# A change to a kernel

A Trainium2 kernel in Tile for eight cores. Each change is traced through the code before it is run; then its result is given, and at the end why.

## The inputs

From the reference program:

~~~python
kernel_name = 'mk_xattn_seq_d1_seqx_r2_ee4a18'
~~~

The reference program's inputs, by name, type and shape, before any split over the cores:

~~~text
x: bfloat16 [32, 512, 512]
ctx_1024: bfloat16 [32, 77, 512]
L0_xattn_norm_w: bfloat16 [512]
L0_xattn_Wq: bfloat16 [512, 512]
L0_xattn_Wkv: bfloat16 [1024, 512]
L0_xattn_Wo: bfloat16 [512, 512]
~~~

## The kernel

This version passes the check below.

~~~python
import numpy as np
import concourse.bass as bass
import concourse.tile as tile
from concourse import mybir
from concourse.libnrt import (
    PhysicalAddress,
    get_dma_mask_from_physical,
    logical_to_physical_core_id,
)
BF = mybir.dt.bfloat16
F32 = mybir.dt.float32
ALU = mybir.AluOpType
ACT = mybir.ActivationFunctionType
ET = mybir.EngineType
NB = 4
T = 512
D = 512
S = 77
H = 16
HD = 32
G = 4
SCALE = 1.0 / float(np.sqrt(HD))
EPS = 1e-6
def input_shard_spec():
    return {}
def _tables():
    half = HD // 2
    inv = 1.0 / 10000.0 ** (np.arange(half, dtype=np.float64) / half)
    freq = np.concatenate([inv, inv])
    fr = np.tile(freq, 4)
    c = np.arange(T)
    t = 4 * (c % 128) + c // 128
    ang = fr[:, None] * t[None, :]
    kk = np.arange(S)
    angk = fr[:, None] * kk[None, :]
    R = np.zeros((HD, HD))
    for d in range(half):
        R[d, d + half] = -1.0
        R[d + half, d] = 1.0
    Rb = np.kron(np.eye(4), R)
    cols = [
        np.eye(128),
        Rb.T,
        Rb,
        np.ones((128, 32)),
        np.cos(angk),
        np.sin(angk),
        np.cos(ang),
        np.sin(ang),
    ]
    return np.concatenate(cols, axis=1).astype(np.float32)
def kernel(tc: tile.TileContext, ins: dict, outs: list) -> None:
    nc = tc.nc
    x, ctx = ins["x"], ins["ctx_1024"]
    nw, wq, wkv, wo = (ins["L0_xattn_" + n] for n in ("norm_w", "Wq", "Wkv", "Wo"))
    out = outs[0]
    import ml_dtypes
    tab_np = _tables().astype(ml_dtypes.bfloat16)
    tab_d = nc.inline_tensor(tab_np, name="rope_tables")
    NT = tab_np.shape[1]
    pid = nc.sync.partition_id()
    from contextlib import ExitStack
    with ExitStack() as st:
        const = st.enter_context(tc.sbuf_pool(name="const", bufs=1))
        work = st.enter_context(tc.sbuf_pool(name="work", bufs=2))
        ps_s = st.enter_context(tc.psum_pool(name="ps_s", bufs=1))
        ps = st.enter_context(tc.psum_pool(name="ps", bufs=1))
        recv = const.tile([128, 7, NB, 4 * D], BF, name="recv")
        NK = 416 + 2 * S
        tab = const.tile([128, NK], BF, name="tab")
        tabq = const.tile([128, 2 * T], BF, name="tabq")
        ident = tab[:, 0:128]
        RbT = tab[:, 128:256]
        ones = tab[:, 384:416]
        cosk = tab[:, 416 : 416 + S]
        sink = tab[:, 416 + S : 416 + 2 * S]
        cosq = tabq[:, 0:T]
        sinq = tabq[:, T : 2 * T]
        x_sb = const.tile([128, NB, 4, D], BF, name="x_sb")
        ctx_sb = work.tile([S, NB, D], BF, name="ctx_sb", bufs=1)
        nw_sb = const.tile([128, 4], BF, name="nw_sb")
        nwf = const.tile([128, 4], F32, name="nwf")
        ss = const.tile([128, NB, 4], F32, name="ss")
        rr = const.tile([128, NB, 4], F32, name="rr")
        warm = const.tile([128, T], BF, name="warm")
        mhalf = const.tile([128, 4], F32, name="mhalf")
        ctxT = [const.tile([128, 4, S], BF, name=f"ctxT{i}") for i in range(NB)]
        K1 = [const.tile([128, G, S], BF, name=f"K1_{i}") for i in range(NB)]
        K2 = [const.tile([128, G, S], BF, name=f"K2_{i}") for i in range(NB)]
        V = [const.tile([S, D], BF, name=f"V{b}") for b in range(NB)]
        wT = {n: const.tile([128, 4, D], BF, name="w" + n) for n in "kqvo"}
        raw = {}
        wsrc = {"k": wkv[0:D, :], "q": wq, "v": wkv[D : 2 * D, :], "o": wo}
        def load_w(eng, nm):
            raw[nm] = work.tile([128, 4, D], BF, name="raw", bufs=2)
            eng.dma_start(out=raw[nm][:], in_=wsrc[nm].rearrange("(n p) d -> p n d", p=128))
        def load_x(b, th=None):
            js = slice(0, 4) if th is None else slice(2 * th, 2 * th + 2)
            nc.sync.dma_start(
                out=x_sb[:, b, js, :],
                in_=x[bass.ds(pid * NB + b, 1)].rearrange("o (p j) d -> p (o j) d", j=4)[:, js, :],
            )
        nc.scalar.dma_start(out=tab[:], in_=tab_d[:, 0:NK])
        load_w(nc.scalar, "k")
        with nc.allow_non_contiguous_dma(reason="512 norm weights"):
            nc.scalar.dma_start(out=nw_sb[:], in_=nw.rearrange("(k p) -> p k", p=128))
        nc.sync.dma_start(
            out=ctx_sb[:],
            in_=ctx[bass.ds(pid * NB, NB)].rearrange("b s d -> s b d"),
        )
        load_x(0, 0)
        load_w(nc.sync, "q")
        nc.sync.dma_start(out=tabq[:], in_=tab_d[:, NK : NK + 2 * T])
        load_x(0, 1)
        va, ac = nc.vector, nc.scalar
        rot = ["m0", "m1", "m2", "m3"]
        cnt = [0]
        lim = [4]
        def bank(shape, dt):
            t = ps.tile(shape, dt, name=rot[cnt[0] % lim[0]])
            cnt[0] += 1
            return t
        def copy(eng, o_, i_):
            if eng is nc.scalar:
                eng.copy(out=o_, in_=i_)
            else:
                eng.tensor_copy(out=o_, in_=i_)
        def w_trans(nm, k, eng):
            pt = bank([128, D], BF)
            for n in range(4):
                nc.tensor.transpose(pt[:, n * 128 : (n + 1) * 128], raw[nm][:, n, k * 128 : (k + 1) * 128], ident)
            if nm == "q":
                if eng is nc.scalar:
                    nc.scalar.activation(out=wT[nm][:, k, :], in_=pt[:], func=ACT.Copy, scale=nwf[:, k : k + 1])
                else:
                    nc.vector.tensor_scalar(out=wT[nm][:, k, :], in0=pt[:], scalar1=nwf[:, k : k + 1], scalar2=None, op0=ALU.mult)
            else:
                copy(eng, wT[nm][:, k, :], pt[:])
        def ctx_trans(b, eng):
            pt = bank([128, 4, 128], BF)
            for k in range(4):
                nc.tensor.transpose(pt[:, k, 0:S], ctx_sb[:, b, k * 128 : (k + 1) * 128], ident[0:S, 0:S])
            copy(eng, ctxT[b][:], pt[:, :, 0:S])
        KB, RB = {}, {}
        def key_mm(b, eng):
            pk = bank([128, G, S], F32)
            for g in range(G):
                for k in range(4):
                    nc.tensor.matmul(pk[:, g, :], lhsT=wT["k"][:, k, g * 128 : (g + 1) * 128], rhs=ctxT[b][:, k, :], start=k == 0, stop=k == 3)
            KB[b] = work.tile([128, G, S], BF, name="kb")
            copy(eng, KB[b][:], pk[:])
        def key_rot(b, eng):
            pr = bank([128, G, S], F32)
            nc.tensor.matmul(pr[:], lhsT=RbT, rhs=KB[b][:], start=True, stop=True)
            RB[b] = work.tile([128, G, S], BF, name="rb")
            copy(eng, RB[b][:], pr[:])
        def key_rope(b, e):
            kb, rb = KB[b], RB[b]
            ta = work.tile([128, G, S], BF, name="kta")
            tb = work.tile([128, G, S], BF, name="ktb")
            cb, sb = (t.unsqueeze(1).to_broadcast([128, G, S]) for t in (cosk, sink))
            mul, add, sub = ALU.mult, ALU.add, ALU.subtract
            e.tensor_tensor(out=K1[b][:], in0=kb[:], in1=cb, op=mul)
            e.tensor_tensor(out=K2[b][:], in0=kb[:], in1=sb, op=mul)
            e.tensor_tensor(out=ta[:], in0=rb[:], in1=sb, op=mul)
            e.tensor_tensor(out=tb[:], in0=rb[:], in1=cb, op=mul)
            e.tensor_tensor(out=K1[b][:], in0=K1[b][:], in1=ta[:], op=add)
            e.tensor_tensor(out=K2[b][:], in0=K2[b][:], in1=tb[:], op=sub)
        def values(b, eng):
            pv = bank([S, D], F32)
            for k in range(4):
                nc.tensor.matmul(pv[:], lhsT=ctxT[b][:, k, :], rhs=wT["v"][:, k, :], start=k == 0, stop=k == 3)
            copy(eng, V[b][:], pv[:])
        def square(b, j, eng):
            if eng is nc.scalar:
                junk = work.tile([128, D], BF, name="junkA", bufs=1)
                eng.activation(out=junk[:], in_=x_sb[:, b, j, :], func=ACT.Square, accum_out=ss[:, b, j : j + 1])
            elif eng is nc.gpsimd:
                junk = work.tile([128, D], F32, name="junkP", bufs=1)
                eng.tensor_tensor(out=junk[:], in0=x_sb[:, b, j, :], in1=x_sb[:, b, j, :], op=ALU.mult)
                eng.tensor_reduce(out=ss[:, b, j : j + 1], in_=junk[:], axis=mybir.AxisListType.X, op=ALU.add)
            else:
                junk = work.tile([128, D], BF, name="junkV", bufs=1)
                eng.scalar_tensor_tensor(out=junk[:], in0=x_sb[:, b, j, :], scalar=1.0, in1=x_sb[:, b, j, :], op0=ALU.mult, op1=ALU.mult, accum_out=ss[:, b, j : j + 1])
        def rstat(b, th):
            js = slice(2 * th, 2 * th + 2)
            nc.gpsimd.tensor_scalar(out=rr[:, b, js], in0=ss[:, b, js], scalar1=1.0 / D, scalar2=EPS, op0=ALU.mult, op1=ALU.add)
            nc.gpsimd.tensor_tensor(out=rr[:, b, js], in0=rr[:, b, js], in1=mhalf[:, 0:2], op=ALU.pow)
        xT, oT, y, AB, PP, RD = {}, {}, {}, {}, {}, {}
        HT = T // 2
        XN = {}
        def x_norm(hb, jj):
            b, th = divmod(hb, 2)
            j = 2 * th + jj
            XN[hb, jj] = work.tile([128, D], BF, name="xn")
            nc.vector.tensor_scalar(out=XN[hb, jj][:], in0=x_sb[:, b, j, :], scalar1=rr[:, b, j : j + 1], scalar2=None, op0=ALU.mult)
        def x_trans(hb, jj, eng):
            b, th = divmod(hb, 2)
            j = 2 * th + jj
            if jj == 0:
                xT[hb] = work.tile([128, 4, HT], BF, name="xT")
            xn = XN.pop((hb, jj))
            pt = bank([128, 4, 128], BF)
            for k in range(4):
                nc.tensor.transpose(pt[:, k, :], xn[:, k * 128 : (k + 1) * 128], ident)
            copy(eng, xT[hb][:, :, jj * 128 : (jj + 1) * 128], pt[:])
        def q_proj(u):
            hb, gp = divmod(u, 2)
            th = hb % 2
            pq = bank([128, 2, HT], F32)
            for gg in range(2):
                g = 2 * gp + gg
                for k in range(4):
                    nc.tensor.matmul(pq[:, gg, :], lhsT=wT["q"][:, k, g * 128 : (g + 1) * 128], rhs=xT[hb][:, k, :], start=k == 0, stop=k == 3)
            A = work.tile([128, 2, HT], BF, name="A")
            B = work.tile([128, 2, HT], BF, name="B")
            for t_, tb in ((A, cosq), (B, sinq)):
                w = tb[:, th * HT : (th + 1) * HT].unsqueeze(1).to_broadcast([128, 2, HT])
                nc.vector.tensor_tensor(out=t_[:], in0=pq[:], in1=w, op=ALU.mult)
            AB[u] = (A, B)
        def scores(u):
            hb, gp = divmod(u, 2)
            b = hb // 2
            sc = ps_s.tile([S, 4, 2, HT], F32, name="sc")
            for gg in range(2):
                for Kx, Q, first in ((K1, AB[u][0], True), (K2, AB[u][1], False)):
                    for h in range(4):
                        r = slice(32 * h, 32 * h + 32)
                        nc.tensor.matmul(sc[:, h, gg, :], lhsT=Kx[b][r, 2 * gp + gg, :], rhs=Q[r, gg, :], start=first, stop=not first)
            P = work.tile([S, 4, 2, HT], BF, name="P")
            nc.scalar.activation(out=P[:], in_=sc[:], func=ACT.Exp, scale=SCALE)
            PP[u] = P
        def dennum(u):
            hb, gp = divmod(u, 2)
            b = hb // 2
            P = PP.pop(u)
            den = ps.tile([128, 2, HT], F32, name="m2")
            num = ps.tile([128, 2, HT], F32, name="m3")
            for h in range(4):
                r = slice(32 * h, 32 * h + 32)
                nc.tensor.matmul(den[r], lhsT=ones[0:S, :], rhs=P[:, h], start=True, stop=True, tile_position=(0, 32 * h))
            for gg in range(2):
                for h in range(4):
                    r = slice(32 * h, 32 * h + 32)
                    c0 = (2 * gp + gg) * 128 + 32 * h
                    nc.tensor.matmul(num[r, gg, :], lhsT=V[b][:, c0 : c0 + 32], rhs=P[:, h, gg, :], start=True, stop=True, tile_position=(0, 32 * h))
            nc.scalar.activation(out=den[:], in_=den[:], func=ACT.Ln)
            rden = work.tile([128, 2, HT], BF, name="rden")
            nc.scalar.activation(out=rden[:], in_=den[:], func=ACT.Exp, scale=-1.0)
            RD[u] = (num, rden)
        def o_mult(u):
            hb, gp = divmod(u, 2)
            if gp == 0:
                oT[hb] = work.tile([128, G, HT], BF, name="oT")
            num, rden = RD.pop(u)
            nc.vector.tensor_tensor(out=oT[hb][:, 2 * gp : 2 * gp + 2, :], in0=num[:], in1=rden[:], op=ALU.mult)
        PO = {}
        def w_mm(hb, jj, gs, new=True):
            if gs[0] == 0 and new:
                PO[hb, jj] = bank([128, D], F32)[:]
            for g in gs:
                nc.tensor.matmul(PO[hb, jj], lhsT=oT[hb][:, g, jj * 128 : (jj + 1) * 128], rhs=wT["o"][:, g, :], start=g == 0, stop=g == 3)
        def w_add(hb, jj):
            b, th = divmod(hb, 2)
            if jj == 0:
                y[hb] = work.tile([128, 2, D], BF, name="y")
            nc.vector.tensor_tensor(out=y[hb][:, jj, :], in0=PO.pop((hb, jj)), in1=x_sb[:, b, 2 * th + jj, :], op=ALU.add)
        def ship(cc, hb, jj, nj, slot):
            b, th = divmod(hb, 2)
            j0 = 2 * th + jj
            f = slice(j0 * D, (j0 + nj) * D)
            sems = cc.sems[2 * slot : 2 * slot + 2]
            def dst_rows(bb):
                return out[bb].rearrange("(p j) d -> p j d", j=4)[:, j0 : j0 + nj, :]
            for arm in tc.SwitchCoreId([ET.Pool, ET.SP], n=128):
                rank = arm.logical % 8
                base = arm.logical - rank
                if rank:
                    dst = logical_to_physical_core_id(base, arm.node_id_4)
                    pa = PhysicalAddress.from_phys(dst, node_id=arm.node_id_4)
                    cc.remote_dma(
                        recv[:, rank - 1, b, f],
                        y[hb][:, jj : jj + nj].rearrange("p j d -> p (j d)"),
                        remote_sem=sems[rank // 4],
                        pid=pa.pnc,
                        routing_id=pa.rid,
                        dma_engine_mask=get_dma_mask_from_physical(int(arm), dst),
                    )
                else:
                    if hb == 0:
                        cc.wait_entry_barrier(synchronizes=[recv[:]])
                    nc.sync.dma_start(out=dst_rows(b), in_=y[hb][:, jj : jj + nj])
                    for half in range(2):
                        rs = range(max(4 * half, 1), 4 * half + 4)
                        inc = 0
                        for r in rs:
                            src = logical_to_physical_core_id(base + r, arm.node_id_4)
                            inc += bin(get_dma_mask_from_physical(src, int(arm))).count("1")
                        cc.wait_inc(sems[half], inc, acquire=[recv[:, rs[0] - 1 : rs[-1], b, f]])
                        for r in rs:
                            nc.sync.dma_start(
                                out=dst_rows(r * NB + b),
                                in_=recv[:, r - 1, b, f].rearrange("p (j d) -> p j d", j=nj),
                            )
        def heat(n):
            for _ in range(n):
                nc.tensor.matmul(hot[:], lhsT=warm[:, 0:128], rhs=warm[:], start=True, stop=True)
        sqe = nc.scalar
        NH = 2 * NB
        NU = 2 * NH
        with tc.collective(replica_groups=[list(range(8))], shared_outs=[recv[:]], sems=2 * (NH + 1)) as cc, \
                tc.manual_schedule(engines={ET.PE, ET.Activation, ET.DVE, ET.Pool}):
            nc.vector.memset(warm[:], 0.0)
            nc.gpsimd.memset(mhalf[:], -0.5)
            nc.scalar.preload_act_table_set("natural_log_exp_and_others")
            hot = ps_s.tile([128, T], F32, name="sc")
            heat(9)
            for k in range(4):
                w_trans("k", k, (va, ac)[k % 2])
            ctx_trans(0, ac)
            load_w(nc.sync, "v")
            heat(2)
            key_mm(0, ac)
            square(0, 0, va)
            square(0, 1, ac)
            rstat(0, 0)
            key_rot(0, ac)
            nc.vector.tensor_copy(out=nwf[:], in_=nw_sb[:])
            heat(2)
            for k in range(4):
                w_trans("q", k, (va, ac)[k % 2])
            x_norm(0, 0)
            x_norm(0, 1)
            x_trans(0, 0, ac)
            x_trans(0, 1, va)
            load_x(1)
            load_w(nc.sync, "o")
            for b in range(2, NB):
                load_x(b)
            heat(1)
            key_rope(0, va)
            q_proj(0)
            square(0, 2, ac)
            square(0, 3, ac)
            rstat(0, 1)
            x_norm(1, 0)
            x_norm(1, 1)
            x_trans(1, 0, va)
            heat(3)
            lim[0] = 2
            for s in range(NU + 2):
                if 2 <= s < NU + 2:
                    o_mult(s - 2)
                if s < NU:
                    scores(s)
                if s == 0:
                    for k in range(4):
                        w_trans("v", k, va)
                if s + 1 < NU:
                    q_proj(s + 1)
                if s == 0:
                    values(0, va)
                if 1 <= s <= NU:
                    dennum(s - 1)
                if s + 3 < NU:
                    x_trans(*divmod(s + 3, 2), va)
                if s == 2:
                    for k in range(4):
                        w_trans("o", k, (va, ac)[k % 2])
                w = s - 3
                if 0 <= w < NU - 2:
                    hb, jj = divmod(w, 2)
                    w_mm(hb, jj, range(G))
                    w_add(hb, jj)
                    if jj:
                        ship(cc, hb, 0, 2, hb)
                if s % 4 == 1 and s < 12:
                    b = s // 4 + 1
                    ctx_trans(b, va)
                    key_mm(b, va)
                if s % 4 == 2 and s < 12:
                    b = s // 4 + 1
                    key_rot(b, va)
                if s % 4 == 3 and s < 12:
                    values(s // 4 + 1, va)
                for i in range(4, 16):
                    if s == max(i - 6, 0):
                        square(*divmod(i, 4), sqe)
                        if i % 2:
                            rstat(i // 4, i % 4 // 2)
                if s % 4 == 2 and s < 12:
                    key_rope(s // 4 + 1, nc.gpsimd)
                if s + 4 < NU:
                    x_norm(*divmod(s + 4, 2))
                if s == NU:
                    fin = ps_s.tile([128, 2, D], F32, name="sc")
                    for jj in range(2):
                        PO[NH - 1, jj] = fin[:, jj, :]
                        w_mm(NH - 1, jj, range(2), False)
                if s == NU + 1:
                    for jj in range(2):
                        w_mm(NH - 1, jj, range(2, G))
                        w_add(NH - 1, jj)
                        ship(cc, NH - 1, jj, 1, NH - 1 + jj)
~~~

## The check

Each version is built for the chip and then run in the instruction-level simulator with its race detector on. The run must end, and the outputs must be finite and agree with the reference within bounds. A version can fail by a data race, a semaphore race, a deadlock, NaN or inf, wrong values, a read of memory that it has not written, or a refusal by the build. The simulator fills memory that was never written with NaN and refuses most reads of bytes that still belong to an earlier tile. Tile gives a tile its slot at its first write; tiles of one tag take their slots in the order in which the code first writes them, while other ready work may be reordered; a deadlock over slots is found when the kernel is built.

## Change 1, to the kernel above

~~~diff
--- before.py
+++ after.py
@@ -115,9 +115,11 @@
         va, ac = nc.vector, nc.scalar
         rot = ["m0", "m1", "m2", "m3"]
         cnt = [0]
-        lim = [4]
+        fixed = [None]
         def bank(shape, dt):
-            t = ps.tile(shape, dt, name=rot[cnt[0] % lim[0]])
+            if fixed[0] is not None:
+                return ps.tile(shape, dt, name=fixed[0])
+            t = ps.tile(shape, dt, name=rot[cnt[0] % 4])
             cnt[0] += 1
             return t
         def copy(eng, o_, i_):
@@ -216,8 +218,13 @@
             B = work.tile([128, 2, HT], BF, name="B")
             for t_, tb in ((A, cosq), (B, sinq)):
                 w = tb[:, th * HT : (th + 1) * HT].unsqueeze(1).to_broadcast([128, 2, HT])
+                pend.append((t_, pq, w))
+            AB[u] = (A, B)
+        pend = []
+        def q_rope():
+            for t_, pq, w in pend:
                 nc.vector.tensor_tensor(out=t_[:], in0=pq[:], in1=w, op=ALU.mult)
-            AB[u] = (A, B)
+            pend.clear()
         def scores(u):
             hb, gp = divmod(u, 2)
             b = hb // 2
@@ -340,58 +347,74 @@
             heat(1)
             key_rope(0, va)
             q_proj(0)
+            q_rope()
             square(0, 2, ac)
             square(0, 3, ac)
             rstat(0, 1)
             x_norm(1, 0)
             x_norm(1, 1)
             x_trans(1, 0, va)
-            heat(3)
-            lim[0] = 2
-            for s in range(NU + 2):
-                if 2 <= s < NU + 2:
+            scores(0)
+            x_trans(1, 1, va)
+            q_proj(1)
+            for i in (4, 5, 6):
+                square(1, i - 4, ac)
+            rstat(1, 0)
+            q_rope()
+            for k in range(4):
+                w_trans("v", k, va)
+            values(0, va)
+            x_norm(2, 0)
+            fixed[0] = "m1"
+            q_proj(2)
+            for s in range(1, NU + 2):
+                b = s // 4 + 1
+                if s >= 2:
                     o_mult(s - 2)
                 if s < NU:
                     scores(s)
-                if s == 0:
-                    for k in range(4):
-                        w_trans("v", k, va)
-                if s + 1 < NU:
-                    q_proj(s + 1)
-                if s == 0:
-                    values(0, va)
-                if 1 <= s <= NU:
-                    dennum(s - 1)
                 if s + 3 < NU:
+                    fixed[0] = "m0"
                     x_trans(*divmod(s + 3, 2), va)
+                dennum(s - 1) if s <= NU else None
+                q_rope()
                 if s == 2:
                     for k in range(4):
+                        fixed[0] = ("m0", "m1")[k % 2]
                         w_trans("o", k, (va, ac)[k % 2])
+                i = s + 6
+                if i < 16:
+                    square(*divmod(i, 4), (ac, va)[i % 2])
+                if s + 4 < NU:
+                    x_norm(*divmod(s + 4, 2))
                 w = s - 3
                 if 0 <= w < NU - 2:
+                    fixed[0] = "m0"
                     hb, jj = divmod(w, 2)
                     w_mm(hb, jj, range(G))
+                fixed[0] = "m1"
+                if b < NB:
+                    if s == 1:
+                        ctx_trans(1, va)
+                        key_mm(1, va)
+                    elif s % 4 == 0:
+                        ctx_trans(b, va)
+                    elif s % 4 == 1:
+                        key_mm(b, va)
+                    elif s % 4 == 2:
+                        key_rot(b, va)
+                    else:
+                        values(b, va)
+                if s + 2 < NU:
+                    q_proj(s + 2)
+                if 0 <= w < NU - 2:
                     w_add(hb, jj)
                     if jj:
                         ship(cc, hb, 0, 2, hb)
-                if s % 4 == 1 and s < 12:
-                    b = s // 4 + 1
-                    ctx_trans(b, va)
-                    key_mm(b, va)
-                if s % 4 == 2 and s < 12:
-                    b = s // 4 + 1
-                    key_rot(b, va)
-                if s % 4 == 3 and s < 12:
-                    values(s // 4 + 1, va)
-                for i in range(4, 16):
-                    if s == max(i - 6, 0):
-                        square(*divmod(i, 4), sqe)
-                        if i % 2:
-                            rstat(i // 4, i % 4 // 2)
-                if s % 4 == 2 and s < 12:
-                    key_rope(s // 4 + 1, nc.gpsimd)
-                if s + 4 < NU:
-                    x_norm(*divmod(s + 4, 2))
+                if i < 16 and i % 2:
+                    rstat(i // 4, i % 4 // 2)
+                if b < NB and s % 4 == 2:
+                    key_rope(b, nc.gpsimd)
                 if s == NU:
                     fin = ps_s.tile([128, 2, D], F32, name="sc")
                     for jj in range(2):
~~~

### Trace

1. Hunks in order.
- `bank`: `lim` goes; `fixed` can force a tag (m0 or m1), else `rot[cnt[0] % 4]`.
- `q_proj`: the two multiplications by cos/sin move to `q_rope()` through the list `pend`. This touches the PSUM tile `pq` and the tags A and B.
- Prologue: `heat(3)` goes. `q_rope`, `scores(0)`, `x_trans(1, 1)`, `q_proj(1)`, three squares, `rstat(1, 0)`, `w_trans("v")`, `values(0)`, `x_norm(2, 0)` and `q_proj(2)` come in.
- Loop: it starts at s=1. `q_proj` runs two units ahead, `w_add` comes after `q_proj`, context work is spread over s, and half the squares move to VectorE.

2. Names first. `lim` is used only in the `bank` line and in `lim[0] = 2`, and both are removed. `pend` is bound before any call of `q_proj` and is only appended to and cleared. `hb, jj` are set in the first `if 0 <= w` and reused in the second. Between them run only function calls with their own locals. The loop `for jj in range(2)` at s=NU stands after `w_add`. `i` and `b` are not rebound within a trip.

3. PSUM space: `sc` is 4*2*256*4 = 8192 B, 4 banks; m0 to m3 are one bank each. That makes 8 banks, as many as exist, and no tag is added.

4. PE, ScalarE, VectorE and Pool keep the written order, so a slot deadlock needs a tile whose last access is written after the first write of the tile taking its slot. Prologue counts: k weights 0-3; ctx m0, key_mm m1, key_rot m2; q weights m3, m0, m1, m2; x_trans(0,0) m3, (0,1) m0; q_proj(0) m1; x_trans(1,0) m2; x_trans(1,1) m3; q_proj(1) m0; v weights m1, m2, m3, m0; values(0) m1; q_proj(2) m1 by `fixed`.

5. Does a v transpose overwrite a projection not yet multiplied? q_proj(0) on m1 is read by the first `q_rope()`. q_proj(1) on m0 is read by the second, written before `w_trans("v", k, va)`. VectorE meets that `q_rope` before the four v copies, so the k=3 transpose waits for a read that can run.

6. q_proj(2) leaves m1 unread at loop entry. Trip s=1: `scores(1)`, then x_trans(2,0) on m0, dennum(0) on m2/m3, then `q_rope()` reads m1. Only afterwards come ctx_trans(1), key_mm(1) and q_proj(3), all on m1, the first two copied out at once. Nothing takes m1 too early.

7. Trip s=2: `q_rope()` reads q_proj(3), then the o weights use m0, m1, m0, m1, each copied at once; key_rot(1) and q_proj(4) follow on m1. Trip s=7: values(2), then q_proj(9). Trip s=13 issues q_proj(15). Trip s=14 multiplies it for scores(15) at s=15. In s=15 `pend` is empty.

8. Is the delayed `w_add` dangerous to m0? In trip s, m0 carries x_trans(s+3), copied at once, then `w_mm`. The calls up to `w_add` run under `fixed[0] = "m1"`. The next m0 tile, x_trans of trip s+1 or, once x_trans has ended, its `w_mm`, comes after `w_add`. VectorE's copies of the m1 group depend on nothing that waits for `w_add`, so no cycle forms.

9. m2/m3: dennum(s-1) needs num of unit s-2, read by `o_mult(s - 2)` at the head of the same trip. That multiplication needs `rden` from trip s-1. The first den/num follow the v weights on m2 and m3, already copied. The chain holds.

10. `sc`: hot's last write is `heat(1)`, before scores(0). Each later `sc` waits for the Exp of the previous one. `fin` at s=16 waits for the Exp of scores(15). Its halves lie in separate banks, as [128, 2, 512] F32 has 2048 B per half.

11. A and B, two slots: `q_rope` in trip s writes unit s+1 and needs unit s-1, last read by scores(s-1) one trip before. P of unit s needs dennum(s-2), in trip s-1. oT[hb] at s=2hb+2 needs w_mm(hb-2, 1) at s=2hb. Each reuse is behind its last read.

12. Is each xT complete before its projection? q_proj(u=2hb) runs in trip 2hb-2, and x_trans(hb,1) runs earlier in that trip, as s+3 = 2hb+1. For q_proj(2) both x_trans(1,0) and (1,1) are in the prologue. xT[hb] is rewritten from trip 2hb-3, and q_proj(2hb-3), the last reader of xT[hb-2], is in trip 2hb-5. xn(s+4) needs x_trans(s+2), one trip earlier.

13. Norm statistics: squares 4, 5, 6 in the prologue are (1,0), (1,1), (1,2), so rstat(1,0) has both inputs for x_norm(2,0). Square 7 and rstat(1,1) come in s=1, x_norm(3,0) in s=2. Generally rstat falls in s=2hb-5 and x_norm(hb,0) in s=2hb-4, so `rr` is always written first. Squares run to i=15 at s=9.

14. New operand legality: odd squares go to VectorE in the `junkV` form that square(0,0) uses. Its inputs are one SBUF tensor read twice, hence from one quadrant; the Trainium skill ties the Vector hang to SBUF inputs that start in different quadrants. `q_rope` has one PSUM tensor input (`pq`) and one SBUF input, within the skill's limit of one PSUM tensor input per VectorE instruction.

15. Keys and values: s=1 does ctx and key_mm of batch 1, s=2 key_rot and rope, s=3 values. scores(4) in s=4 is the first use of K1[1], and dennum(4) in s=5 of V[1]. For batch 2 the steps are s=4, 5, 6, 7 and the first use is s=8. For batch 3 they are 8, 9, 10, 11 and the first use is s=12. V[0] and wT["v"] are done in the prologue. kb and rb of batch 2 reuse batch 0's slots, freed by key_rope(0).

16. Raw weights: "o" takes the slot of "q", freed by the q transposes; "v" takes that of "k". Squares of batch 1 wait for `load_x(1)`, which depends on no later compute.

17. Communication: ship(hb) runs at s=2hb+4 for hb 0 to 6, then the two last parts, with the same slots, semaphores and counts. On Pool the order stays ship, rstat, key_rope. y[hb] is first written at s=2hb+3, after ship(hb-2) at s=2hb. The removed `heat(3)` carried no data.

18. The riskiest access is the held projection on m1, read one trip later. `q_rope()` stands before every m1 writer of its trip, and the `fixed[0] = "m0"` lines keep x_trans and w_mm off that bank. No fault was found; the version is forecast to pass, with residual risk in builder details of the collective blocks.

Verdict before the run: it passes the check (chance of passing: 88 in 100).

### Result

The version passed the check.

## Why change 1 passed

A near version read memory that it had not written, or went out of bounds:

~~~text
concourse.bass_interp.WorkerFailure: Worker process crashed during simulation: 1 (exit code 1), 2 (exit code 1), 3 (exit code 1), 4 (exit code 1), 5 (exit code 1), 6 (exit code 1), 7 (exit code 1), 8 (exit code 1)
Worker 1 raised RuntimeError: Attempt to read data for sbuf tensor rr_116 (id: 14) accessed memory that's uninitialized
(The other workers' errors are in this exception's `raised`, and on stderr.)
~~~

From that version to this one:

~~~diff
--- before.py
+++ after.py
@@ -357,7 +357,6 @@
             scores(0)
             x_trans(1, 1, va)
-            x_norm(2, 0)
             q_proj(1)
-            for i in (4, 5):
+            for i in (4, 5, 6):
                 square(1, i - 4, ac)
             rstat(1, 0)
@@ -366,4 +365,5 @@
                 w_trans("v", k, va)
             values(0, va)
+            x_norm(2, 0)
             fixed[0] = "m1"
             q_proj(2)
@@ -383,5 +383,5 @@
                         fixed[0] = ("m0", "m1")[k % 2]
                         w_trans("o", k, (va, ac)[k % 2])
-                i = s + 5
+                i = s + 6
                 if i < 16:
                     square(*divmod(i, 4), (ac, va)[i % 2])
~~~

The rule comes from the code and the message: a statistic in `rr` must be written before the `x_norm` that scales by it. `x_norm` reads `rr[:, b, j : j + 1]`; only `rstat` writes it.

In this version `for i in (4, 5, 6):` and `rstat(1, 0)` precede `x_norm(2, 0)`, which reads `rr[:, 1, 0:1]`. In the loop `i = s + 6` runs `rstat` for i=7 at s=1; `x_norm(3, 0)` reads its result at s=2. Later pairs keep this one-trip lead, although `rstat` stands below `x_norm` in the body.

The near version wrote `x_norm(2, 0)` before `rstat(1, 0)`, so nothing had written batch 1 of `rr`. The message names uninitialized `rr_116`. It does not name the reader; `x_norm(2, 0)` is likely, being first. Its `i = s + 5` held a second fault, masked in that run: i=7 fell at s=2, where `x_norm(3, 0)` came above `rstat(1, 1)`. `s + 6` and the third prologue square close it.

On a chip. No chip run of this version is shown, and a pass in the simulator leaves that open.

The trace in hindsight. Step 13 decided it, and its counts recompute: squares (1,0), (1,1), (1,2) in the prologue, `rstat` for half block hb at s=2hb-5, `x_norm(hb, 0)` at s=2hb-4, i=15 at s=9. Step 18 named the held m1 projection as riskiest, while the near version broke on `rr`; step 13 had already closed that place. The pass settles, for the simulator, the doubts on the collective blocks left open in step 18 and the slot orders of steps 4 to 12.

To carry over. When a software pipeline moves a normalisation forward, check for the prologue and for a general trip that the statistic's writer is written before its reader, counting their order inside the loop body.
